# A change to a kernel

A Trainium2 kernel in Tile for eight cores. Each change is traced through the code before it is run; then its result is given, and at the end why.

## The inputs

From the reference program:

~~~python
kernel_name = 'mk_adj_preln_d1_adj_r2_890202'
_drawn_inputs = setup_float32
def setup_float32(seed: int=0):
    np.random.seed(seed)
    _w = jnp.asarray
    def _rec_inputs():
        import jax
        import jax.numpy as jnp
        _gk = jax.random.key(0)
        x = -0.0005207 + 1.001 * jax.random.normal(jax.random.fold_in(_gk, 1), (8192, 128), jnp.float32)
        _a = jax.random.bernoulli(jax.random.fold_in(_gk, 2), 0.000976562, (8192, 8192))
        _a = jnp.logical_or(_a, jnp.swapaxes(_a, -1, -2))
        _a = jnp.logical_or(_a, jnp.eye(8192, dtype=bool))
        _af = _a.astype(jnp.float32)
        _af = _af * jax.random.uniform(jax.random.fold_in(_gk, 3), (8192, 8192), jnp.float32, 0.05, 1)
        adj = _af
        return (x, adj)
    x, adj = _rec_inputs()
    def _L0_gnn_setup():
        import jax, jax.numpy as jnp
        import numpy as np
        N = 8192
        IN_DIM = 128
        OUT_DIM = 128
        def _message(X, A, W):
            deg = jnp.sum(A, axis=1, keepdims=True)
            A_norm = A / jnp.where(deg > 0, deg, 1.0)
            return A_norm @ X @ W
        key = jax.random.key(0)
        k1, k2, k3, k4 = jax.random.split(key, 4)
        X = jax.random.normal(k1, (N, IN_DIM), dtype=jnp.float32)
        A = jax.random.uniform(k2, (N, N), dtype=jnp.float32)
        W_in = jax.random.normal(k3, (IN_DIM, OUT_DIM), dtype=jnp.float32) / np.sqrt(IN_DIM)
        W_out = jax.random.normal(k4, (IN_DIM, OUT_DIM), dtype=jnp.float32) / np.sqrt(IN_DIM)
        return {'X': X, 'A': A, 'W_in': W_in, 'W_out': W_out}
    _L0_gnn_all = _L0_gnn_setup()
    _L0_gnn_in = {k: v for k, v in _L0_gnn_all.items() if k in ('W_in', 'W_out')}
    del _L0_gnn_all
    return {'x': x, 'adj': adj, 'L0_gnn_W_in': _L0_gnn_in['W_in'], 'L0_gnn_W_out': _L0_gnn_in['W_out']}
def setup_float32(seed=0):
    import zlib
    import numpy as np
    out = dict(_drawn_inputs(seed))
    spreads = {}
    factors = {}
    for name, (base, spread) in spreads.items():
        noise = np.random.default_rng([zlib.crc32(name.encode()), seed]).standard_normal(out[name].shape)
        drawn = base * np.exp(spread * noise) if base else spread * noise
        out[name] = jnp.asarray(drawn.astype(out[name].dtype))
    for name, factor in factors.items():
        out[name] = (out[name] * factor).astype(out[name].dtype)
    return out
def setup_inputs():
    return {k: jnp.asarray(v).astype(jnp.bfloat16) for k, v in setup_float32(0).items()}
~~~

## The kernel

This version passes the check below.

~~~python
import concourse.bass as bass
import concourse.tile as tile
from concourse import mybir
from concourse.masks import make_identity
from concourse.replica_groups import get_cc_xor_peer_info
from contextlib import ExitStack
FP32 = mybir.dt.float32
BF16 = mybir.dt.bfloat16
U32 = mybir.dt.uint32
ALU = mybir.AluOpType
ACTF = mybir.ActivationFunctionType
GROUPS = [list(range(8))]
EPS = 1e-5
W = 130
RING = 6
def input_shard_spec():
    return {}
def kernel(tc, ins, outs):
    nc = tc.nc
    x, adj = ins["x"], ins["adj"]
    w_in, w_out = ins["L0_gnn_W_in"], ins["L0_gnn_W_out"]
    out = outs[0]
    with ExitStack() as es:
        const = es.enter_context(tc.tile_pool(name="const", bufs=1))
        lpool = es.enter_context(tc.tile_pool(name="lpool", bufs=RING))
        tpool = es.enter_context(tc.tile_pool(name="tpool", bufs=2))
        spool = es.enter_context(tc.tile_pool(name="spool", bufs=3))
        zpool = es.enter_context(tc.tile_pool(name="zpool", bufs=2))
        ps = es.enter_context(
            tc.tile_pool(name="ps", bufs=1, space=bass.MemoryType.PSUM)
        )
        pid = nc.sync.partition_id()
        xs = const.tile([128, 4, 256], BF16, name="xs")
        xv = x[:, :].rearrange("(g k c q s) d -> c k g q (s d)", g=4, k=4, c=8, s=2)
        def load_x(eng, core, k):
            eng.dma_start(
                out=xs[:, k, :],
                in_=xv[bass.ds(core, 1), k, :, :, :].rearrange("o g q e -> (o g) q e"),
            )
        wi = const.tile([128, 128], BF16, name="wi")
        wo = const.tile([128, 128], BF16, name="wo")
        epst = const.tile([128, 1], FP32, name="epst")
        nc.gpsimd.memset(epst[:], EPS)
        warm = const.tile([128, 1], FP32, name="warm")
        load_x(nc.sync, pid, 0)
        nc.scalar.activation(warm[:], epst[:], ACTF.Sqrt)
        av = adj[:, :].rearrange(
            "(a t c r s) (g k j) -> c t k g r s a j", a=4, t=4, c=8, s=2, g=4, k=4
        )
        lt = {}
        def load(kp, t2, behind=None, halfway=None):
            t = lpool.tile([128, 2, 4, 512], BF16, name="lt")
            lt[kp, t2] = t
            for g in range(4):
                if g == 2 and halfway is not None:
                    halfway()
                last = nc.sync.dma_start(
                    out=t[32 * g : 32 * g + 32, :, :, :],
                    in_=av[bass.ds(pid, 1), t2, kp, g, :, :, :, :].rearrange(
                        "o r s a j -> (o r) s a j"
                    ),
                )
                if behind is not None:
                    follow(last, behind, "the first exchange goes ahead of the loads")
                    behind = None
        gran = [(kp, t2) for kp in range(4) for t2 in range(4)]
        load(*gran[0], halfway=lambda: load_x(nc.sync, pid, 1))
        load_x(nc.sync, pid, 2)
        load_x(nc.sync, pid, 3)
        idle = const.tile([128, 512], BF16, name="idle")
        nc.vector.memset(idle[:], 0.0)
        pw = ps.tile([128, 512], FP32, name="m")
        for _ in range(10):
            nc.tensor.matmul(
                pw[:], lhsT=idle[:, 0:128], rhs=idle[:], start=True, stop=True
            )
        ident = const.tile([128, 128], BF16, name="ident")
        make_identity(nc, ident[:])
        sel = const.tile([128, 4, 4, 32], BF16, name="sel")
        for g in range(4):
            nc.gpsimd.tensor_copy(
                sel[:, :, g, :], ident[:].rearrange("p (a r) -> p a r", a=4)
            )
        nc.gpsimd.dma_start(out=wi[:], in_=w_in[:, :])
        nc.gpsimd.dma_start(out=wo[:], in_=w_out[:, :])
        gall = const.tile([128, 4, 8, 2 * W], BF16, name="gall")
        zrecv = [const.tile([128, 8, 256], BF16, name=f"zrecv{k}") for k in range(4)]
        oall = const.tile([128, 4, 8, 256], BF16, name="oall")
        cs = [const.tile([128, 8, 2, 1 + (k == 3)], FP32, name=f"cs{k}") for k in range(4)]
        crecv012 = const.tile([128, 3, 8, 2], FP32, name="crecv012")
        crecv3 = const.tile([128, 8, 2, 2], FP32, name="crecv3")
        cc = es.enter_context(
            tc.collective(
                replica_groups=GROUPS,
                shared_outs=[gall[:], *[z[:] for z in zrecv], oall[:], crecv012[:], crecv3[:]],
                sems=16,
            )
        )
        st = const.tile([128, 8, 6], FP32, name="st")
        mv = const.tile([128, 8, 2], FP32, name="mv")
        rstd = const.tile([128, 8], FP32, name="rstd")
        hh = spool.tile([128, 2, 8, 128], BF16, name="scr")
        hn, hT = hh[:, 0, :, :], hh[:, 1, :, :]
        h4 = const.tile([128, 4, 8, 128], BF16, name="h4")
        gmine = const.tile([128, 4, 2, W], BF16, name="gmine")
        nc.gpsimd.memset(gmine[:, :, :, 128:130], 1.0)
        def stats(kp):
            for t in (2 * kp, 2 * kp + 1):
                d0 = 128 * (t % 2)
                nc.vector.bn_stats(st[:, t, :], xs[:, kp, d0 : d0 + 128])
            for t in (2 * kp, 2 * kp + 1):
                nc.vector.bn_aggr(mv[:, t, :], st[:, t, :])
        def root(t0, t1):
            nc.scalar.activation(
                rstd[:, t0:t1], mv[:, t0:t1, 1], ACTF.Sqrt, bias=epst[:]
            )
        def recip(t0, t1):
            nc.vector.reciprocal(rstd[:, t0:t1], rstd[:, t0:t1])
        def scale(kp, eng):
            for t in (2 * kp, 2 * kp + 1):
                d0 = 128 * (t % 2)
                eng.tensor_scalar(
                    hn[:, t, :],
                    xs[:, kp, d0 : d0 + 128],
                    mv[:, t, 0:1],
                    rstd[:, t : t + 1],
                    op0=ALU.subtract,
                    op1=ALU.mult,
                )
        pts, phs, pgs = {}, {}, {}
        def turn(kp):
            pts[kp] = ps.tile([128, 2, 128], BF16, name="y1")
            for s in range(2):
                nc.tensor.transpose(pts[kp][:, s, :], hn[:, 2 * kp + s, :], ident[:])
        def spread(kp, a2, bank):
            ph = ps.tile([128, 2, 256], FP32, name=bank)
            phs[kp, a2] = ph
            for aa in range(2):
                nc.tensor.matmul(
                    ph[:, aa, :],
                    lhsT=sel[:, 2 * a2 + aa, :, :].rearrange("p g r -> p (g r)"),
                    rhs=hn[:, 2 * kp : 2 * kp + 2, :].rearrange("p t d -> p (t d)"),
                    start=True,
                    stop=True,
                )
        def keep_columns(kp):
            nc.scalar.activation(hT[:, 2 * kp : 2 * kp + 2, :], pts[kp][:], ACTF.Relu)
        def keep_rows(kp, a2, on_dve=False):
            dst = h4[:, 2 * a2 : 2 * a2 + 2, 2 * kp : 2 * kp + 2, :].rearrange(
                "p a t d -> p a (t d)"
            )
            if on_dve:
                nc.vector.tensor_scalar(dst, phs[kp, a2][:], 0.0, None, op0=ALU.max)
            else:
                nc.scalar.activation(dst, phs[kp, a2][:], ACTF.Relu)
        def project(kp):
            pgs[kp] = ps.tile([128, 2, 128], FP32, name="y1")
            for s in range(2):
                nc.tensor.matmul(
                    pgs[kp][:, s, :],
                    lhsT=hT[:, 2 * kp + s, :],
                    rhs=wi[:],
                    start=True,
                    stop=True,
                )
            return nc.scalar.copy(gmine[:, kp, :, 0:128], pgs[kp][:])
        def follow(later, earlier, reason):
            tc.add_manual_dep(
                later.ins,
                earlier.ins.name,
                mybir.DependencyInfo(
                    mybir.DependencyClass.Sync, mybir.DependencyReason.DATA
                ),
                reason=reason,
            )
        def send_g(kp, behind=None):
            inc = cc.remote_dma_broadcast_einops(
                gall[:, kp, :, :],
                gmine[:, kp, :, :].rearrange("p s w -> p (s w)"),
                remote_sem=cc.sems[kp],
                repeat="R p f -> S p R f",
            )
            if behind is not None:
                follow(cc.last_trigger, behind, "the first loads go ahead of the exchange")
            cc.wait_inc(cc.sems[kp], inc, acquire=[gall[:, kp, :, :]])
        zb = {}
        tt = {}
        zs = {}
        yb = [None] * 3
        junk_a = const.tile([128, 1024], BF16, name="junk_a")
        junk_v = [const.tile([128, 512], BF16, name=f"junk_v{i}") for i in range(2)]
        xo = const.tile([128, 8, 128], FP32, name="xo")
        slot_of = {0: (2, 0), 1: (2, 1), 2: (0, 0), 3: (0, 1), 4: (1, 0), 5: (1, 1), 6: (0, 2), 7: (1, 2)}
        def y_of(i):
            bank, slot = slot_of[i]
            return yb[bank][:, slot, :]
        def do_z(kp, t2, ss=(0, 1)):
            if t2 == 0 and ss[0] == 0:
                zb[kp] = [ps.tile([128, 512], FP32, name=f"z{g}") for g in range(4)]
                zs[kp] = zpool.tile([128, 8, 256], BF16, name="zs")
            for s in ss:
                for a in range(4):
                    for g in range(4):
                        nc.tensor.matmul(
                            zb[kp][g][:],
                            lhsT=h4[32 * g : 32 * g + 32, a, 2 * t2 + s, :],
                            rhs=lt[kp, t2][32 * g : 32 * g + 32, s, a, :],
                            start=(t2 == 0 and s == 0 and a == 0),
                            stop=(t2 == 3 and s == 1 and a == 3),
                            tile_position=(32 * g, 0),
                        )
        def evac_z(kp):
            for g in range(4):
                dst = zs[kp][:, :, 64 * g : 64 * g + 64]
                src = zb[kp][g][:].rearrange("p (c j) -> p c j", c=8)
                if kp == 3 and g % 2 == 0:
                    nc.vector.tensor_copy(dst, src)
                else:
                    nc.scalar.copy(dst, src)
        def do_t(kp, t2):
            if t2 == 0:
                tt[kp] = tpool.tile([128, 8, 1024, 2], BF16, name="tt")
            src = (
                lt[kp, t2][:]
                .rearrange("p s a j -> p (s a j)")
                .bitcast(U32)
                .rearrange("p (a b c) -> p b a c", a=8, b=8)
            )
            dst = (
                tt[kp][:]
                .rearrange("p b i s -> p (b i s)")
                .bitcast(U32)
                .rearrange("p (b t a r) -> p t b a r", b=8, t=4, a=8)
            )
            for b in range(0, 8, 4):
                done = nc.vector.transpose(dst[:, t2, b : b + 4, :, :], src[:, b : b + 4, :, :])
            return done
        halved = {}
        def rows_of(kp, h):
            return (0, 1024) if kp < 3 else (512 * h, 512 * h + 512)
        def halve(kp, bs, h=0):
            i0, i1 = rows_of(kp, h)
            half = (i1 - i0) // 2
            for b in bs:
                f = spool.tile([128, 512, 2], FP32, name="scr")
                nc.gpsimd.tensor_tensor(
                    f[:, 0:half, :],
                    tt[kp][:, b, i0 : i0 + half, :],
                    tt[kp][:, b, i0 + half : i1, :],
                    op=ALU.add,
                )
                halved[kp, b, h] = f[:, 0:half, :]
        def sum_on_act(kp, bs, h=0):
            i0, i1 = rows_of(kp, h)
            for b in bs:
                src = halved.get((kp, b, h), tt[kp][:, b, i0:i1, :])
                n = src.shape[1]
                for s in range(2):
                    junk = junk_a[:, n * (s % (1024 // n)) :][:, 0:n]
                    if (kp, b, h) in halved:
                        junk = src[:, :, s]
                    nc.scalar.activation(
                        junk,
                        src[:, :, s],
                        ACTF.Copy,
                        accum_out=cs[kp][:, b, s, h : h + 1],
                    )
        def sum_on_dve(kp, bs, h=0):
            i0, i1 = rows_of(kp, h)
            half = (i1 - i0) // 2
            for b in bs:
                for s in range(2):
                    nc.vector.scalar_tensor_tensor(
                        junk_v[s][:, 0:half],
                        tt[kp][:, b, i0 : i0 + half, s],
                        1.0,
                        tt[kp][:, b, i0 + half : i1, s],
                        op0=ALU.mult,
                        op1=ALU.add,
                        accum_out=cs[kp][:, b, s, h : h + 1],
                    )
        def send_z(kp):
            inc = cc.remote_dma_broadcast_einops(
                zrecv[kp][:],
                zs[kp][:],
                remote_sem=cc.sems[4 + kp],
                rearrange="R p S f -> S p R f",
            )
            cc.wait_inc(cc.sems[4 + kp], inc, acquire=[zrecv[kp][:]])
        def send_c(kp):
            dst = crecv3[:].rearrange("p c s h -> p c (s h)")
            if kp < 3:
                dst = crecv012[:, kp, :, :]
            inc = cc.remote_dma_broadcast_einops(
                dst,
                cs[kp][:].rearrange("p c s h -> p c (s h)"),
                remote_sem=cc.sems[12 + kp],
                rearrange="R p S f -> S p R f",
            )
            cc.wait_inc(cc.sems[12 + kp], inc, acquire=[dst])
        def do_y(kp, t2, tiles=(0, 1)):
            if yb[0] is None:
                for i in range(3):
                    yb[i] = ps.tile([128, 3, 129], FP32, name=f"y{i}")
            for b0 in (0, 4):
                for i in [2 * t2 + n for n in tiles]:
                    for b in range(b0, b0 + 4):
                        for s in range(2):
                            nc.tensor.matmul(
                                y_of(i),
                                lhsT=tt[kp][:, b, 128 * i : 128 * i + 128, s],
                                rhs=gall[:, kp, b, s * W : s * W + 129],
                                start=(kp == 0 and b == 0 and s == 0 and slot_of[i][1] == 0),
                                stop=(kp == 3 and b == 7 and s == 1),
                                skip_group_check=True,
                            )
        def guarded_reciprocal(dst, src, low):
            nc.vector.tensor_scalar(low, src, 0.0, None, op0=ALU.is_le)
            nc.vector.scalar_tensor_tensor(
                dst, src, 0.0, low, op0=ALU.max, op1=ALU.add
            )
            nc.vector.reciprocal(dst, dst)
        rc = const.tile([128, 8], FP32, name="rc")
        rr = const.tile([128, 8], FP32, name="rr")
        low = const.tile([128, 8], FP32, name="low")
        cdeg = const.tile([128, 8], FP32, name="cdeg")
        def do_rc(last):
            if last:
                some, src, axis = (
                    slice(6, 8),
                    crecv3[:].rearrange("p c s h -> p s c h"),
                    mybir.AxisListType.XY,
                )
                dst = cdeg[:, some]
            else:
                some, src, axis = (
                    slice(0, 6),
                    crecv012[:].rearrange("p k c s -> p k s c"),
                    mybir.AxisListType.X,
                )
                dst = cdeg[:, some].rearrange("p (k s) -> p k s", k=3)
            nc.vector.tensor_reduce(dst, src, axis=axis, op=ALU.add)
            guarded_reciprocal(rc[:, some], cdeg[:, some], low[:, some])
        zsum = const.tile([128, 4, 256], BF16, name="zsum")
        def reduce_z(kp):
            zr = zrecv[kp]
            f4 = spool.tile([128, 4, 256], FP32, name="scr")
            nc.gpsimd.tensor_tensor(
                f4[:], zr[:, 0:4, :], zr[:, 4:8, :], op=ALU.add
            )
            nc.gpsimd.tensor_tensor(
                f4[:, 0:2, :], f4[:, 0:2, :], f4[:, 2:4, :], op=ALU.add
            )
            nc.gpsimd.tensor_tensor(
                zsum[:, kp, :], f4[:, 0, :], f4[:, 1, :], op=ALU.add
            )
        def do_xo(kp):
            if kp % 2 == 0:
                pzs[kp // 2] = ps.tile([128, 4, 128], FP32, name="m")
            pz = pzs[kp // 2]
            for s in range(2):
                nc.tensor.matmul(
                    pz[:, 2 * (kp % 2) + s, :],
                    lhsT=zsum[:, kp, :].rearrange("p (m s) -> p s m", s=2)[:, s, :],
                    rhs=wo[:],
                    start=True,
                    stop=True,
                )
        pzs = {}
        def keep_xo(kp):
            for s in range(2):
                nc.vector.scalar_tensor_tensor(
                    xo[:, 2 * kp + s, :],
                    pzs[kp // 2][:, 2 * (kp % 2) + s, :],
                    rc[:, 2 * kp + s : 2 * kp + s + 1],
                    xs[:, kp, 128 * s : 128 * s + 128],
                    op0=ALU.mult,
                    op1=ALU.add,
                )
        ov = out[:, :].rearrange("(g k c q s) d -> k g q c (s d)", g=4, k=4, c=8, s=2)
        def finish_tiles(kp, tiles=(0, 1)):
            if len(tiles) == 2:
                two = slice(2 * kp, 2 * kp + 2)
                bank, slot = slot_of[2 * kp]
                guarded_reciprocal(
                    rr[:, two], yb[bank][:, slot : slot + 2, 128], low[:, two]
                )
            for s in tiles:
                i = 2 * kp + s
                if len(tiles) == 1:
                    guarded_reciprocal(
                        rr[:, i : i + 1], y_of(i)[:, 128:129], low[:, i : i + 1]
                    )
                nc.vector.scalar_tensor_tensor(
                    oall[:, kp, 0, 128 * s : 128 * s + 128],
                    y_of(i)[:, 0:128],
                    rr[:, i : i + 1],
                    xo[:, i, :],
                    op0=ALU.mult,
                    op1=ALU.add,
                )
        def finish(kp):
            for arm in tc.SwitchCoreId([mybir.EngineType.Pool], n=512):
                rank = arm.logical % 8
                if rank == 0:
                    arrivals = 0
                    for r in range(1, 8):
                        to = get_cc_xor_peer_info(
                            arm.logical + r, r, node_id_4=arm.node_id_4
                        )
                        arrivals += bin(to.peer_dma_mask).count("1")
                    cc.wait_inc(
                        cc.sems[8 + kp], arrivals, acquire=[oall[:, kp, 1:8, :]]
                    )
                else:
                    to = get_cc_xor_peer_info(
                        arm.logical, rank, node_id_4=arm.node_id_4
                    )
                    cc.remote_dma(
                        oall[:, kp, rank, :],
                        oall[:, kp, 0, :],
                        remote_sem=cc.sems[8 + kp],
                        pid=to.peer_pid,
                        routing_id=to.peer_routing_id,
                        dma_engine_mask=to.peer_dma_mask,
                    )
        def write_out():
            with tc.If(pid == 0):
                for kp in range(4):
                    for g in range(4):
                        nc.sync.dma_start(
                            out=ov[kp, g, :, :, :],
                            in_=oall[32 * g : 32 * g + 32, kp, :, :],
                        )
        es.enter_context(
            tc.manual_schedule(
                engines={
                    mybir.EngineType.PE,
                    mybir.EngineType.DVE,
                    mybir.EngineType.Activation,
                    mybir.EngineType.Pool,
                }
            )
        )
        def step_sums(kp):
            halve(kp, (5, 6))
            sum_on_act(kp, (3,))
            evac_z(kp)
            send_z(kp)
            halve(kp, (7,))
            if kp == 2:
                reduce_z(1)
            sum_on_dve(kp, (0, 1, 2))
            sum_on_act(kp, (5, 4, 6, 7))
            if kp != 1:
                reduce_z(kp)
            send_c(kp)
        stats(0)
        root(0, 2)
        recip(0, 2)
        scale(0, nc.vector)
        turn(0)
        keep_columns(0)
        spread(0, 0, "y0")
        spread(0, 1, "m")
        first = project(0)
        keep_rows(0, 0)
        keep_rows(0, 1, True)
        send_g(0)
        load(*gran[1], behind=first)
        for n in range(2, 16):
            load(*gran[n])
        stats(1)
        root(2, 4)
        recip(2, 4)
        scale(1, nc.vector)
        do_t(0, 0)
        do_z(0, 0)
        turn(1)
        spread(1, 0, "y0")
        spread(1, 1, "m")
        keep_columns(1)
        keep_rows(1, 0)
        keep_rows(1, 1)
        stats(2)
        stats(3)
        root(4, 8)
        recip(4, 8)
        scale(2, nc.vector)
        scale(3, nc.vector)
        do_y(0, 0)
        project(1)
        turn(2)
        spread(2, 0, "y0")
        spread(2, 1, "m")
        keep_columns(2)
        keep_rows(2, 0)
        keep_rows(2, 1)
        do_t(0, 1)
        do_z(0, 1)
        project(2)
        spread(3, 0, "m")
        keep_rows(3, 0)
        do_y(0, 1, (0,))
        turn(3)
        spread(3, 1, "m")
        keep_columns(3)
        keep_rows(3, 1)
        do_y(0, 1, (1,))
        project(3)
        send_g(1, do_t(0, 2))
        do_z(0, 2)
        do_t(0, 3)
        do_z(0, 3)
        do_y(0, 2)
        do_y(0, 3)
        step_sums(0)
        send_g(2, do_t(1, 0))
        do_t(1, 1)
        do_z(1, 0)
        do_z(1, 1)
        do_y(1, 0)
        do_y(1, 1)
        do_t(1, 2)
        send_g(3, do_t(1, 3))
        do_z(1, 2)
        do_z(1, 3)
        step_sums(1)
        do_y(1, 2)
        do_y(1, 3)
        do_t(2, 0)
        do_t(2, 1)
        do_z(2, 0)
        do_z(2, 1)
        do_z(2, 2)
        do_t(2, 2)
        do_t(2, 3)
        do_z(2, 3)
        step_sums(2)
        do_y(2, 0)
        do_y(2, 1)
        do_t(3, 0)
        do_t(3, 1)
        do_z(3, 0)
        do_z(3, 1)
        do_y(2, 2)
        do_t(3, 2)
        sum_on_dve(3, (0, 1))
        sum_on_act(3, (2, 3, 4, 5, 6, 7))
        do_z(3, 2)
        do_xo(0)
        do_xo(1)
        do_t(3, 3)
        do_z(3, 3)
        evac_z(3)
        send_z(3)
        do_rc(False)
        keep_xo(0)
        keep_xo(1)
        do_y(3, 0)
        finish_tiles(0)
        finish(0)
        sum_on_act(3, (3, 4, 5, 6, 7), 1)
        do_y(3, 1)
        do_xo(2)
        finish_tiles(1)
        finish(1)
        sum_on_dve(3, (0, 1, 2), 1)
        reduce_z(3)
        send_c(3)
        do_y(3, 2)
        keep_xo(2)
        finish_tiles(2)
        finish(2)
        do_y(2, 3, (0,))
        do_y(3, 3, (0,))
        do_y(2, 3, (1,))
        do_xo(3)
        do_rc(True)
        keep_xo(3)
        finish_tiles(3, (0,))
        do_y(3, 3, (1,))
        finish_tiles(3, (1,))
        finish(3)
        write_out()
~~~

## The check

Each version is built for the chip and then run in the instruction-level simulator with its race detector on. The run must end, and the outputs must be finite and agree with the reference within bounds. A version can fail by a data race, a semaphore race, a deadlock, NaN or inf, wrong values, a read of memory that it has not written, or a refusal by the build. The simulator fills memory that was never written with NaN and refuses most reads of bytes that still belong to an earlier tile. Tile gives a tile its slot at its first write; tiles of one tag take their slots in the order in which the code first writes them, while other ready work may be reordered; a deadlock over slots is found when the kernel is built. The race detector takes semaphore waits and drains, with what follows from them, as order. Queue order serves between TensorE's matmuls and transposes, except in the row-tile case below; on another engine it does not order a compute instruction's write after an earlier compute instruction's read, whatever the distance. It also counts as data races, when nothing orders them, two engines on one PSUM bank and 32-partition quadrant, reads included; two matmuls from different row tiles of one tiling mode into one bank and quadrant; and two Pool instructions in which different Q7 cores both read or both write the same 16 partitions, the cores being counted from each operand's start partition. A wait on an engine's compute instruction covers its earlier compute instructions. Most reads of SBUF or PSUM bytes last written under another tensor's name are refused, padding included.

## Change 1, to the kernel above

~~~diff
--- before.py
+++ after.py
@@ -44,16 +44,17 @@
         warm = const.tile([128, 1], FP32, name="warm")
         load_x(nc.sync, pid, 0)
         nc.scalar.activation(warm[:], epst[:], ACTF.Sqrt)
+        pid_pool = nc.gpsimd.partition_id()
+        nc.gpsimd.dma_start(out=wi[:], in_=w_in[:, :])
+        load_x(nc.gpsimd, pid_pool, 1)
         av = adj[:, :].rearrange(
             "(a t c r s) (g k j) -> c t k g r s a j", a=4, t=4, c=8, s=2, g=4, k=4
         )
         lt = {}
-        def load(kp, t2, behind=None, halfway=None):
+        def load(kp, t2, behind=None):
             t = lpool.tile([128, 2, 4, 512], BF16, name="lt")
             lt[kp, t2] = t
             for g in range(4):
-                if g == 2 and halfway is not None:
-                    halfway()
                 last = nc.sync.dma_start(
                     out=t[32 * g : 32 * g + 32, :, :, :],
                     in_=av[bass.ds(pid, 1), t2, kp, g, :, :, :, :].rearrange(
@@ -64,9 +65,10 @@
                     follow(last, behind, "the first exchange goes ahead of the loads")
                     behind = None
         gran = [(kp, t2) for kp in range(4) for t2 in range(4)]
-        load(*gran[0], halfway=lambda: load_x(nc.sync, pid, 1))
+        load(*gran[0])
         load_x(nc.sync, pid, 2)
         load_x(nc.sync, pid, 3)
+        load(*gran[1])
         idle = const.tile([128, 512], BF16, name="idle")
         nc.vector.memset(idle[:], 0.0)
         pw = ps.tile([128, 512], FP32, name="m")
@@ -76,24 +78,24 @@
             )
         ident = const.tile([128, 128], BF16, name="ident")
         make_identity(nc, ident[:])
-        sel = const.tile([128, 4, 4, 32], BF16, name="sel")
-        for g in range(4):
+        sel = const.tile([128, 4, 32], BF16, name="sel")
+        for a in range(4):
+            rows = slice(32 * a, 32 * a + 32)
             nc.gpsimd.tensor_copy(
-                sel[:, :, g, :], ident[:].rearrange("p (a r) -> p a r", a=4)
-            )
-        nc.gpsimd.dma_start(out=wi[:], in_=w_in[:, :])
-        nc.gpsimd.dma_start(out=wo[:], in_=w_out[:, :])
+                sel[rows, :, :], ident[rows, None, rows].to_broadcast([32, 4, 32])
+            )
         gall = const.tile([128, 4, 8, 2 * W], BF16, name="gall")
         zrecv = [const.tile([128, 8, 256], BF16, name=f"zrecv{k}") for k in range(4)]
         oall = const.tile([128, 4, 8, 256], BF16, name="oall")
-        cs = [const.tile([128, 8, 2, 1 + (k == 3)], FP32, name=f"cs{k}") for k in range(4)]
-        crecv012 = const.tile([128, 3, 8, 2], FP32, name="crecv012")
+        cs012 = const.tile([128, 8, 3, 2], FP32, name="cs012")
+        cs3 = const.tile([128, 8, 2, 2], FP32, name="cs3")
+        crecv012 = const.tile([128, 8, 3, 2], FP32, name="crecv012")
         crecv3 = const.tile([128, 8, 2, 2], FP32, name="crecv3")
         cc = es.enter_context(
             tc.collective(
                 replica_groups=GROUPS,
                 shared_outs=[gall[:], *[z[:] for z in zrecv], oall[:], crecv012[:], crecv3[:]],
-                sems=16,
+                sems=14,
             )
         )
         st = const.tile([128, 8, 6], FP32, name="st")
@@ -111,7 +113,7 @@
             for t in (2 * kp, 2 * kp + 1):
                 nc.vector.bn_aggr(mv[:, t, :], st[:, t, :])
         def root(t0, t1):
-            nc.scalar.activation(
+            return nc.scalar.activation(
                 rstd[:, t0:t1], mv[:, t0:t1, 1], ACTF.Sqrt, bias=epst[:]
             )
         def recip(t0, t1):
@@ -132,29 +134,37 @@
             pts[kp] = ps.tile([128, 2, 128], BF16, name="y1")
             for s in range(2):
                 nc.tensor.transpose(pts[kp][:, s, :], hn[:, 2 * kp + s, :], ident[:])
-        def spread(kp, a2, bank):
-            ph = ps.tile([128, 2, 256], FP32, name=bank)
-            phs[kp, a2] = ph
-            for aa in range(2):
-                nc.tensor.matmul(
-                    ph[:, aa, :],
-                    lhsT=sel[:, 2 * a2 + aa, :, :].rearrange("p g r -> p (g r)"),
-                    rhs=hn[:, 2 * kp : 2 * kp + 2, :].rearrange("p t d -> p (t d)"),
-                    start=True,
-                    stop=True,
-                )
+        def spread(kp):
+            for half in range(2):
+                for a in (2 * half, 2 * half + 1):
+                    if half == 0:
+                        phs[kp, a] = ps.tile(
+                            [128, 2, 256], FP32, name=("y0", "m")[a % 2]
+                        )
+                    nc.tensor.matmul(
+                        phs[kp, a % 2][:, half, :],
+                        lhsT=sel[32 * a : 32 * a + 32, :, :].rearrange(
+                            "p g r -> p (g r)"
+                        ),
+                        rhs=hn[
+                            32 * a : 32 * a + 32, 2 * kp : 2 * kp + 2, :
+                        ].rearrange("p t d -> p (t d)"),
+                        start=True,
+                        stop=True,
+                        tile_position=(32 * a, 0),
+                    )
         def keep_columns(kp):
             nc.scalar.activation(hT[:, 2 * kp : 2 * kp + 2, :], pts[kp][:], ACTF.Relu)
-        def keep_rows(kp, a2, on_dve=False):
-            dst = h4[:, 2 * a2 : 2 * a2 + 2, 2 * kp : 2 * kp + 2, :].rearrange(
+        def keep_rows(kp, odd, on_dve=False):
+            dst = h4[:, odd::2, 2 * kp : 2 * kp + 2, :].rearrange(
                 "p a t d -> p a (t d)"
             )
             if on_dve:
-                nc.vector.tensor_scalar(dst, phs[kp, a2][:], 0.0, None, op0=ALU.max)
+                nc.vector.tensor_scalar(dst, phs[kp, odd][:], 0.0, None, op0=ALU.max)
             else:
-                nc.scalar.activation(dst, phs[kp, a2][:], ACTF.Relu)
+                nc.scalar.activation(dst, phs[kp, odd][:], ACTF.Relu)
         def project(kp):
-            pgs[kp] = ps.tile([128, 2, 128], FP32, name="y1")
+            pgs[kp] = ps.tile([128, 2, 128], FP32, name="y2")
             for s in range(2):
                 nc.tensor.matmul(
                     pgs[kp][:, s, :],
@@ -236,6 +246,8 @@
                 done = nc.vector.transpose(dst[:, t2, b : b + 4, :, :], src[:, b : b + 4, :, :])
             return done
         halved = {}
+        def sum_at(kp, b, s, h):
+            return cs012[:, b, kp, s : s + 1] if kp < 3 else cs3[:, b, s, h : h + 1]
         def rows_of(kp, h):
             return (0, 1024) if kp < 3 else (512 * h, 512 * h + 512)
         def halve(kp, bs, h=0):
@@ -263,7 +275,7 @@
                         junk,
                         src[:, :, s],
                         ACTF.Copy,
-                        accum_out=cs[kp][:, b, s, h : h + 1],
+                        accum_out=sum_at(kp, b, s, h),
                     )
         def sum_on_dve(kp, bs, h=0):
             i0, i1 = rows_of(kp, h)
@@ -277,7 +289,7 @@
                         tt[kp][:, b, i0 + half : i1, s],
                         op0=ALU.mult,
                         op1=ALU.add,
-                        accum_out=cs[kp][:, b, s, h : h + 1],
+                        accum_out=sum_at(kp, b, s, h),
                     )
         def send_z(kp):
             inc = cc.remote_dma_broadcast_einops(
@@ -287,17 +299,17 @@
                 rearrange="R p S f -> S p R f",
             )
             cc.wait_inc(cc.sems[4 + kp], inc, acquire=[zrecv[kp][:]])
-        def send_c(kp):
-            dst = crecv3[:].rearrange("p c s h -> p c (s h)")
-            if kp < 3:
-                dst = crecv012[:, kp, :, :]
+        def send_c(last):
+            dst, src = (crecv3, cs3) if last else (crecv012, cs012)
+            dst = dst[:].rearrange("p c k s -> p c (k s)")
+            sem = cc.sems[13 if last else 12]
             inc = cc.remote_dma_broadcast_einops(
                 dst,
-                cs[kp][:].rearrange("p c s h -> p c (s h)"),
-                remote_sem=cc.sems[12 + kp],
+                src[:].rearrange("p c k s -> p c (k s)"),
+                remote_sem=sem,
                 rearrange="R p S f -> S p R f",
             )
-            cc.wait_inc(cc.sems[12 + kp], inc, acquire=[dst])
+            cc.wait_inc(sem, inc, acquire=[dst])
         def do_y(kp, t2, tiles=(0, 1)):
             if yb[0] is None:
                 for i in range(3):
@@ -314,12 +326,11 @@
                                 stop=(kp == 3 and b == 7 and s == 1),
                                 skip_group_check=True,
                             )
-        def guarded_reciprocal(dst, src, low):
+        def guard(dst, src, low):
             nc.vector.tensor_scalar(low, src, 0.0, None, op0=ALU.is_le)
             nc.vector.scalar_tensor_tensor(
                 dst, src, 0.0, low, op0=ALU.max, op1=ALU.add
             )
-            nc.vector.reciprocal(dst, dst)
         rc = const.tile([128, 8], FP32, name="rc")
         rr = const.tile([128, 8], FP32, name="rr")
         low = const.tile([128, 8], FP32, name="low")
@@ -335,13 +346,14 @@
             else:
                 some, src, axis = (
                     slice(0, 6),
-                    crecv012[:].rearrange("p k c s -> p k s c"),
+                    crecv012[:].rearrange("p c k s -> p k s c"),
                     mybir.AxisListType.X,
                 )
                 dst = cdeg[:, some].rearrange("p (k s) -> p k s", k=3)
             nc.vector.tensor_reduce(dst, src, axis=axis, op=ALU.add)
-            guarded_reciprocal(rc[:, some], cdeg[:, some], low[:, some])
-        zsum = const.tile([128, 4, 256], BF16, name="zsum")
+            guard(rc[:, some], cdeg[:, some], low[:, some])
+        zsum = const.tile([128, 3, 256], BF16, name="zsum")
+        zpart = const.tile([128, 4, 256], BF16, name="zpart")
         def reduce_z(kp):
             zr = zrecv[kp]
             f4 = spool.tile([128, 4, 256], FP32, name="scr")
@@ -354,18 +366,27 @@
             nc.gpsimd.tensor_tensor(
                 zsum[:, kp, :], f4[:, 0, :], f4[:, 1, :], op=ALU.add
             )
+        def reduce_last():
+            zr = zrecv[3]
+            nc.gpsimd.tensor_tensor(
+                zpart[:], zr[:, 0:4, :], zr[:, 4:8, :], op=ALU.add
+            )
         def do_xo(kp):
             if kp % 2 == 0:
                 pzs[kp // 2] = ps.tile([128, 4, 128], FP32, name="m")
             pz = pzs[kp // 2]
+            parts = [zpart[:, c, :] for c in range(4)]
+            if kp < 3:
+                parts = [zsum[:, kp, :]]
             for s in range(2):
-                nc.tensor.matmul(
-                    pz[:, 2 * (kp % 2) + s, :],
-                    lhsT=zsum[:, kp, :].rearrange("p (m s) -> p s m", s=2)[:, s, :],
-                    rhs=wo[:],
-                    start=True,
-                    stop=True,
-                )
+                for c, part in enumerate(parts):
+                    nc.tensor.matmul(
+                        pz[:, 2 * (kp % 2) + s, :],
+                        lhsT=part.rearrange("p (m s) -> p s m", s=2)[:, s, :],
+                        rhs=wo[:],
+                        start=(c == 0),
+                        stop=(c == len(parts) - 1),
+                    )
         pzs = {}
         def keep_xo(kp):
             for s in range(2):
@@ -374,7 +395,7 @@
                     pzs[kp // 2][:, 2 * (kp % 2) + s, :],
                     rc[:, 2 * kp + s : 2 * kp + s + 1],
                     xs[:, kp, 128 * s : 128 * s + 128],
-                    op0=ALU.mult,
+                    op0=ALU.divide,
                     op1=ALU.add,
                 )
         ov = out[:, :].rearrange("(g k c q s) d -> k g q c (s d)", g=4, k=4, c=8, s=2)
@@ -382,13 +403,13 @@
             if len(tiles) == 2:
                 two = slice(2 * kp, 2 * kp + 2)
                 bank, slot = slot_of[2 * kp]
-                guarded_reciprocal(
+                guard(
                     rr[:, two], yb[bank][:, slot : slot + 2, 128], low[:, two]
                 )
             for s in tiles:
                 i = 2 * kp + s
                 if len(tiles) == 1:
-                    guarded_reciprocal(
+                    guard(
                         rr[:, i : i + 1], y_of(i)[:, 128:129], low[:, i : i + 1]
                     )
                 nc.vector.scalar_tensor_tensor(
@@ -396,7 +417,7 @@
                     y_of(i)[:, 0:128],
                     rr[:, i : i + 1],
                     xo[:, i, :],
-                    op0=ALU.mult,
+                    op0=ALU.divide,
                     op1=ALU.add,
                 )
         def finish(kp):
@@ -452,65 +473,62 @@
                 reduce_z(1)
             sum_on_dve(kp, (0, 1, 2))
             sum_on_act(kp, (5, 4, 6, 7))
+            if kp == 2:
+                send_c(False)
             if kp != 1:
                 reduce_z(kp)
-            send_c(kp)
         stats(0)
         root(0, 2)
         recip(0, 2)
         scale(0, nc.vector)
+        spread(0)
         turn(0)
         keep_columns(0)
-        spread(0, 0, "y0")
-        spread(0, 1, "m")
-        first = project(0)
+        project(0)
         keep_rows(0, 0)
         keep_rows(0, 1, True)
-        send_g(0)
-        load(*gran[1], behind=first)
         for n in range(2, 16):
             load(*gran[n])
+        nc.gpsimd.dma_start(out=wo[:], in_=w_out[:, :])
         stats(1)
         root(2, 4)
+        stats(2)
         recip(2, 4)
         scale(1, nc.vector)
+        root(4, 6)
+        stats(3)
+        recip(4, 6)
+        scale(2, nc.vector)
+        send_g(0, root(6, 8))
+        recip(6, 8)
+        scale(3, nc.vector)
         do_t(0, 0)
         do_z(0, 0)
+        spread(1)
         turn(1)
-        spread(1, 0, "y0")
-        spread(1, 1, "m")
         keep_columns(1)
+        project(1)
         keep_rows(1, 0)
         keep_rows(1, 1)
-        stats(2)
-        stats(3)
-        root(4, 8)
-        recip(4, 8)
-        scale(2, nc.vector)
-        scale(3, nc.vector)
-        do_y(0, 0)
-        project(1)
         turn(2)
-        spread(2, 0, "y0")
-        spread(2, 1, "m")
         keep_columns(2)
+        project(2)
+        spread(2)
         keep_rows(2, 0)
         keep_rows(2, 1)
         do_t(0, 1)
         do_z(0, 1)
-        project(2)
-        spread(3, 0, "m")
+        spread(3)
+        turn(3)
+        keep_columns(3)
+        project(3)
         keep_rows(3, 0)
-        do_y(0, 1, (0,))
-        turn(3)
-        spread(3, 1, "m")
-        keep_columns(3)
         keep_rows(3, 1)
-        do_y(0, 1, (1,))
-        project(3)
+        do_y(0, 0)
+        do_y(0, 1)
         send_g(1, do_t(0, 2))
+        do_t(0, 3)
         do_z(0, 2)
-        do_t(0, 3)
         do_z(0, 3)
         do_y(0, 2)
         do_y(0, 3)
@@ -519,11 +537,11 @@
         do_t(1, 1)
         do_z(1, 0)
         do_z(1, 1)
+        do_t(1, 2)
+        do_z(1, 2)
         do_y(1, 0)
         do_y(1, 1)
-        do_t(1, 2)
         send_g(3, do_t(1, 3))
-        do_z(1, 2)
         do_z(1, 3)
         step_sums(1)
         do_y(1, 2)
@@ -532,47 +550,48 @@
         do_t(2, 1)
         do_z(2, 0)
         do_z(2, 1)
+        do_t(2, 2)
         do_z(2, 2)
-        do_t(2, 2)
+        do_y(2, 0)
         do_t(2, 3)
         do_z(2, 3)
         step_sums(2)
-        do_y(2, 0)
         do_y(2, 1)
+        do_y(2, 2)
         do_t(3, 0)
         do_t(3, 1)
         do_z(3, 0)
         do_z(3, 1)
-        do_y(2, 2)
         do_t(3, 2)
         sum_on_dve(3, (0, 1))
         sum_on_act(3, (2, 3, 4, 5, 6, 7))
         do_z(3, 2)
         do_xo(0)
         do_xo(1)
+        do_y(2, 3, (0,))
+        do_rc(False)
+        keep_xo(0)
+        keep_xo(1)
         do_t(3, 3)
         do_z(3, 3)
         evac_z(3)
         send_z(3)
-        do_rc(False)
-        keep_xo(0)
-        keep_xo(1)
         do_y(3, 0)
+        sum_on_act(3, (4, 5, 6, 7), 1)
+        sum_on_dve(3, (0, 1), 1)
         finish_tiles(0)
         finish(0)
-        sum_on_act(3, (3, 4, 5, 6, 7), 1)
+        sum_on_dve(3, (2, 3), 1)
         do_y(3, 1)
-        do_xo(2)
+        send_c(True)
         finish_tiles(1)
         finish(1)
-        sum_on_dve(3, (0, 1, 2), 1)
-        reduce_z(3)
-        send_c(3)
+        reduce_last()
+        do_xo(2)
         do_y(3, 2)
         keep_xo(2)
         finish_tiles(2)
         finish(2)
-        do_y(2, 3, (0,))
         do_y(3, 3, (0,))
         do_y(2, 3, (1,))
         do_xo(3)
~~~

### Trace

**Step 1. The hunks, in order.**
- Head: `pid_pool`, the `wi` load and `load_x(..., 1)` go to the Pool queue.
- `load` loses `halfway`, and `load(*gran[1])` is issued early.
- `sel` shrinks to `[128, 4, 32]` and is written by four copies of 32 partitions each.
- `cs0..cs3` become `cs012` and `cs3`; `crecv012` is re-laid; `sems=14`.
- `root` returns its instruction.
- `spread` becomes four matmuls of 32 contraction rows on tags y0 and m; `keep_rows` takes `odd::2`; `project` moves to y2.
- `sum_at` appears, and `send_c(last)` uses semaphores 12 and 13.
- `guard` drops the reciprocal, and consumers use `ALU.divide`.
- `zpart` and `reduce_last` appear; `do_xo(3)` accumulates four parts.
- The schedule at the bottom is reordered.

**Step 2. Head loads.** `load_x(nc.gpsimd, pid_pool, 1)` uses a register of the queue that issues it. xs[:, 0..3] are written by four DMAs (Sync, Pool, Sync, Sync) before `stats` reads them. `wi` is loaded before `project`. `wo` is loaded after `project(0)` and is first read by `do_xo(0)`, much later. Each name has its writer.

The lpool has six slots. gran[0] and gran[1] take two, then n = 2..5 fill the rest, and n = 6 waits until `do_t(0, 0)` and `do_z(0, 0)` are done. Neither of those needs a later granule, so no cycle forms.

**Step 3. `sel`.** For a = 1, rows is 32:64. `ident[32:64, None, 32:64]` is a 32×32 identity, broadcast to [32, 4, 32]. Thus sel[32+r, g, r'] = 1 where r = r'. For output partition 32g+r, the matmul gives hn[32a+r], as the old form did. The values agree.

The operands of copy a = 1 start at partition 32, so by the check's rule its cores are counted from there: core 0 serves 32–47. The instructions inside `make_identity` and the memset of `gmine` cover 128 partitions, where core 2 serves 32–47. The Trainium skill says consecutive Pool instructions are no barrier between Q7 cores. Whether a wait falls between these depends on lines inside `make_identity` and on the waits emitted, which are not printed. This stays a possible race.

**Step 4. `spread`, by hand.** The loop is `for half in range(2): for a in (2 * half, 2 * half + 1)`.
- half 0, a = 0: the y0 tile is created; `phs[kp, 0][:, 0, :]` is written with `tile_position=(0, 0)`.
- half 0, a = 1: the m tile is created; `phs[kp, 1][:, 0, :]` at (32, 0).
- half 1, a = 2: `phs[kp, 0][:, 1, :]`, again y0, at (64, 0).
- half 1, a = 3: `phs[kp, 1][:, 1, :]`, again m, at (96, 0).

Each tile is 2 × 256 × 4 = 2048 bytes, exactly one bank. The stationary operand has 4 × 32 = 128 columns, so every matmul writes all four quadrants. So a = 0 and a = 2 are different row tiles of one tiling mode into bank y0, on the same quadrants; a = 1 and a = 3 do the same in m.

Does anything order a = 0 before a = 2? Their bytes are disjoint (columns 0–255 and 256–511), both are on TensorE, and a = 2 waits on no other engine for what a = 0 produced. The alternation only puts one matmul on another row tile between them. Matmuls start and complete in program order, yet different row tiles run concurrently with starts about 4 ns apart, so a = 2 may write while a = 0 still streams its 256 columns. The Trainium skill's PSUM page states that different row tiles may not access one bank at once and that software must synchronise them. Tile gives two TensorE instructions queue order only, which does not serve across row tiles. No `follow` and no semaphore stands between them. This is a data race, already in `spread(0)`.

**Step 5. Does `do_z` show the same shape?** There, g picks both the row tile (`tile_position=(32 * g, 0)`) and the bank (`zb[kp][g]`), so each row tile has its own bank z0..z3. `spread` lacks that property: four row tiles share two banks.

**Step 6. PSUM tags.** Tags z0–z3, m and y0–y2 make eight banks. y1 goes turn(0..3) and then yb[1]; y2 goes project(0..3) and then yb[2]; y0 goes spread(0..3) and then yb[0]. `do_y(0, 0)` now follows `project(3)`, so first writes follow code order. For m: pw, the four spreads, pzs[0], then pzs[1] at `do_xo(2)`, after `keep_xo(1)`. No slot cycle shows.

**Step 7. Sums and semaphores.** Indices 0–3, 4–7, 8–11, 12 and 13 fit `sems=14`. For kp < 3, every b in 0..7 and s in 0..1 is written: DVE 0, 1, 2; ACT 3, 5, 4, 6, 7. For kp = 3: h = 0 has DVE 0, 1 and ACT 2–7; h = 1 has DVE 0–3 and ACT 4–7. `send_c(False)` at kp == 2 comes after all of cs012 in code order. `do_rc(False)` waits for a transfer each core issues before its own `do_rc`, so no cross-core cycle arises. The view `p c k s -> p k s c` matches `[128, 8, 3, 2]`.

**Step 8. Division and zpart.** `guard` leaves max(src, 0) + (src ≤ 0), never zero for finite input, and the divide gives the former product up to rounding. `do_xo(3)` accumulates four parts per s with start on c = 0. s = 0 ends before s = 1 starts, and kp = 2's slots are complete, so a bit clear does no harm.

**Step 9. SBUF in bytes.** const: xs 2048, wi and wo 512, idle 1024, ident 256, sel 256, gall 16640, zrecv 16384, oall 16384, cs 320, crecv 320, st/mv/rstd 288, h4 8192, gmine 2080, junk 4096, xo 4096, the four [128, 8] tiles 128, zsum 1536, zpart 2048, epst and warm 8. Sum 76616. Pools: 49152 + 65536 + 12288 + 8192 = 135168. Total 211784 against about 208 KiB: it fits on the printed lines, with about 1 KB spare. Allocator padding or hidden tiles cannot be counted here.

**Step 10. Weighing.** The row-tile pair of step 4 is met in the first `spread` on every core, with no ordering edge on any schedule. The Pool-core question of step 3 would be the same kind of fault. A build refusal over space is the remaining rival, and the count leaves room. The forecast is a data race in PSUM bank y0 between the a = 0 and a = 2 matmuls of `spread(0)`.

Verdict before the run: it fails with a data race (chance of passing: 6 in 100).

### Result

The version failed with a data race.

~~~text
concourse.bass_interp.WorkerRaceCondition: Worker process crashed during simulation: 1 (exit code 1), 2 (exit code 1), 3 (exit code 1), 4 (exit code 1), 5 (exit code 1), 6 (exit code 1), 7 (exit code 1), 8 (exit code 1)
Worker 1 raised bass_rust.PsumBankConflict: PSUM bank conflict (core 0): PE WRITE(y0_201) and the earlier PE WRITE(y0_201) both use PSUM bank 1, partitions 0-31, and nothing orders them: the earlier instruction is PE instruction #22 and engine PE is only synchronized with PE instructions through #20. PSUM collision: two Tensor Engine matmuls from different row tiles (stationary operands at SBUF partitions 0 and 64, tiling mode 32x128) write the same PSUM bank quadrant (partitions 0-127 and 0-127) without ordering. The PE array runs different row tiles of one tiling mode concurrently; on trn2 t [cut]
Prior Instruction I-202 :  PE Matmult wait:S[DVE_88]>=8 out=[dt.float32@y0_201_set:[[512, 128], [1, 256]]] in=[dt.bfloat16@scr_177_set:[[2048, 32], [1, 256]], dt.bfloat16@sel_156_set:[[128, 32], [1, 128]]] start_tensor_calc=True stop_tensor_calc=True tile_size=(32, 128) tile_position=(0, 0) ldweights=False  layer=timed_kernel
Current Instruction I-205 :  PE Matmult out=[dt.float32@y0_201_set+256:[[512, 128], [1, 256]]] in=[dt.bfloat16@scr_177_set+131072:[[2048, 32], [1, 256]], dt.bfloat16@sel_156_set+8192:[[128, 32], [1, 128]]] start_tensor_calc=True stop_tensor_calc=True tile_size=(32, 128) tile_position=(64, 0) ldweights=False  layer=timed_kernel
Prior Instruction Traceback:
File "kernel.py", line 484, in kernel
spread(0)
File "kernel.py", line 144, in spread
nc.tensor.matmul(
~~~

## Trying a fix

Step 4 already found this fault. The message's I-202 and I-205 are its a = 0 and a = 2 matmuls of `spread(0)`: tile positions (0, 0) and (64, 0), tile size (32, 128), both in bank 1, y0, with PE synchronized only through #20. The m pair and the other spreads repeat it; each row tile needs its own bank.

~~~diff
--- before.py
+++ after.py
@@ -136,32 +136,29 @@
                 nc.tensor.transpose(pts[kp][:, s, :], hn[:, 2 * kp + s, :], ident[:])
         def spread(kp):
-            for half in range(2):
-                for a in (2 * half, 2 * half + 1):
-                    if half == 0:
-                        phs[kp, a] = ps.tile(
-                            [128, 2, 256], FP32, name=("y0", "m")[a % 2]
-                        )
-                    nc.tensor.matmul(
-                        phs[kp, a % 2][:, half, :],
-                        lhsT=sel[32 * a : 32 * a + 32, :, :].rearrange(
-                            "p g r -> p (g r)"
-                        ),
-                        rhs=hn[
-                            32 * a : 32 * a + 32, 2 * kp : 2 * kp + 2, :
-                        ].rearrange("p t d -> p (t d)"),
-                        start=True,
-                        stop=True,
-                        tile_position=(32 * a, 0),
-                    )
+            for a in range(4):
+                phs[kp, a] = ps.tile(
+                    [128, 256], FP32, name=("y0", "m", "y1", "y2")[a]
+                )
+                nc.tensor.matmul(
+                    phs[kp, a][:],
+                    lhsT=sel[32 * a : 32 * a + 32, :, :].rearrange(
+                        "p g r -> p (g r)"
+                    ),
+                    rhs=hn[
+                        32 * a : 32 * a + 32, 2 * kp : 2 * kp + 2, :
+                    ].rearrange("p t d -> p (t d)"),
+                    start=True,
+                    stop=True,
+                    tile_position=(32 * a, 0),
+                )
         def keep_columns(kp):
             nc.scalar.activation(hT[:, 2 * kp : 2 * kp + 2, :], pts[kp][:], ACTF.Relu)
         def keep_rows(kp, odd, on_dve=False):
-            dst = h4[:, odd::2, 2 * kp : 2 * kp + 2, :].rearrange(
-                "p a t d -> p a (t d)"
-            )
-            if on_dve:
-                nc.vector.tensor_scalar(dst, phs[kp, odd][:], 0.0, None, op0=ALU.max)
-            else:
-                nc.scalar.activation(dst, phs[kp, odd][:], ACTF.Relu)
+            for a in (odd, odd + 2):
+                dst = h4[:, a, 2 * kp : 2 * kp + 2, :].rearrange("p t d -> p (t d)")
+                if on_dve:
+                    nc.vector.tensor_scalar(dst, phs[kp, a][:], 0.0, None, op0=ALU.max)
+                else:
+                    nc.scalar.activation(dst, phs[kp, a][:], ACTF.Relu)
         def project(kp):
             pgs[kp] = ps.tile([128, 2, 128], FP32, name="y2")
@@ -482,8 +479,8 @@
         recip(0, 2)
         scale(0, nc.vector)
-        spread(0)
         turn(0)
         keep_columns(0)
         project(0)
+        spread(0)
         keep_rows(0, 0)
         keep_rows(0, 1, True)
@@ -505,8 +502,8 @@
         do_t(0, 0)
         do_z(0, 0)
-        spread(1)
         turn(1)
         keep_columns(1)
         project(1)
+        spread(1)
         keep_rows(1, 0)
         keep_rows(1, 1)
@@ -519,8 +516,8 @@
         do_t(0, 1)
         do_z(0, 1)
-        spread(3)
         turn(3)
         keep_columns(3)
         project(3)
+        spread(3)
         keep_rows(3, 0)
         keep_rows(3, 1)
~~~

Row tiles 0 to 3 now write y0, m, y1 and y2, one bank each. The new risk is a slot cycle on y1 and y2, which `turn` and `project` also use; with `spread` after `project`, every reader of the earlier tile precedes the next first write in code order. No bank is added and SBUF is unchanged. The Pool copies of `sel` ran before the message, so a fault there is less likely. A later hidden fault remains the main doubt. Chance of passing: 77 in 100.

The patched version stopped with an error in the simulator.

~~~text
concourse.bass_interp.WorkerFailure: Worker process crashed during simulation: 1 (exit code 1), 2 (exit code 1), 3 (exit code 1), 5 (exit code 1), 6 (exit code 1), 7 (exit code 1)
Worker 1 raised NotImplementedError: DVE TensorScalarPtr wait:S[PE_88]>=878 out=[dt.float32@xo_184_set:[[1024, 128], [1, 128]]] in=[dt.float32@m_1387_set:[[512, 128], [1, 128]], dt.float32@rc_185_set:[[8, 128], [1, 1]], dt.bfloat16@xs_114_set:[[1024, 128], [1, 128]]] op0=AluOpType.divide reverse0=False op1=AluOpType.add reverse1=False apply_transpose=False is_tensor_scalar_addr=False is_scalar_tensor_tensor=True is_tensor_tensor_scan=False negate_second_output=False  layer=timed_kernel: divide has no VectorE implementation on trn2 (neuron-cc rejects it); use GpSimd
(The other workers' errors are in this exception's `raised`, and on stderr.)
~~~

### A second try, on top of the first

The first fault is gone: worker 1 runs past every `spread` to the `xo` instruction, and another fault that it hid now shows. The message says that `divide` has no VectorE implementation on trn2; its operands, output `xo_184`, inputs `m_1387`, `rc_185` and `xs_114`, are those of `keep_xo`. There change 1 replaced `op0=ALU.mult` by `op0=ALU.divide` and took the reciprocal out of `guard`. `finish_tiles` carries the same slip over `rr` and would stop next. The message suggests GpSimd, but both first operands, `pzs` and `y_of(i)`, lie in PSUM, which GpSimd cannot access. The repair has to supply reciprocals on VectorE again and multiply by them at both places. `guard` serves every `rc` and `rr` range exactly once, so one reciprocal at its end suffices. Step 8 had checked only the arithmetic.

~~~diff
--- before.py
+++ after.py
@@ -329,4 +329,5 @@
                 dst, src, 0.0, low, op0=ALU.max, op1=ALU.add
             )
+            nc.vector.reciprocal(dst, dst)
         rc = const.tile([128, 8], FP32, name="rc")
         rr = const.tile([128, 8], FP32, name="rr")
@@ -393,5 +394,5 @@
                     rc[:, 2 * kp + s : 2 * kp + s + 1],
                     xs[:, kp, 128 * s : 128 * s + 128],
-                    op0=ALU.divide,
+                    op0=ALU.mult,
                     op1=ALU.add,
                 )
@@ -415,5 +416,5 @@
                     rr[:, i : i + 1],
                     xo[:, i, :],
-                    op0=ALU.divide,
+                    op0=ALU.mult,
                     op1=ALU.add,
                 )
~~~

No `divide` remains, and reciprocal and multiply are the forms that the passing kernel used on the same operands. Guarded denominators stay nonzero, `rc` and `rr` are complete before use, and no tile or slot changes. What has not yet run is the tail: `do_xo(3)` over four BF16 parts, the last sums and `finish`. Its orders and rounding look sound in the code, so a further hidden fault is possible but less likely. Chance of passing: 87 in 100.

The patched version passed the check.

The pass confirms that no two row tiles of `spread` write one bank unordered and that the reciprocal form runs; the patched version was not run on a chip. The patch cures both faults. It gives up the `divide`, the placing of `spread` before `turn` and `project` (for `kp` 0, 1 and 3), and the two-block evacuation: each `keep_rows` call now makes two reads instead of one, so four replace two for each `kp`. "Step 8 had checked only the arithmetic" is false: that step also checked the accumulation flags.

## Why change 1 failed

The deciding rule, from the message and the PSUM page of the Trainium skill, is that different row tiles of one tiling mode run concurrently and software must order their writes to a bank; the conflict goes by bank and quadrant, not by bytes. The original `spread` contracted all 128 rows, a single row tile, where queue order is enough.

The second rule comes from the second message: on trn2 VectorE has no `divide`. Before the change, `guarded_reciprocal` and `op0=ALU.mult` kept these lines clear of it.

The first hazard is real on the chip: the PSUM page measures error 1004 for such writes at four or more fp32 columns, and here there are 256.

The trace in hindsight. The forecast was right, and step 4 decided it. One slip is in step 1: "the `wi` load and `load_x(..., 1)` go to the Pool queue"; the `wi` load was already `nc.gpsimd.dma_start` and only moved earlier. The larger miss is in step 8: "the divide gives the former product up to rounding" compares values but does not ask whether VectorE has the operation, and the first try's run stopped there. The byte total of step 9, recounted, is 211784; both failures came in simulation, so the space had not stopped the build. Step 3 rested on unprinted lines of `make_identity`; the patched version keeps the same four copies, starting at partitions 0, 32, 64 and 96, and passed.

To carry over. When a full-height matmul is split by `tile_position` rows, list bank, quadrants and row tile for each piece: two row tiles of one tiling mode that write one bank and quadrant need an explicit order, or a bank each, even with disjoint columns and another matmul issued between them. When an ALU operation is replaced by an equal one, check also that the engine has it.
